# A change to a kernel

A Trainium2 kernel in raw Bass. Each change is traced through the code before it is run; then its result is given, and at the end why.

## The inputs

From the reference program:

~~~python
kernel_name = 'mk_cond_seq_d4_seqx_r8_79cba3'
~~~

The reference program's inputs, by name, type and shape:

~~~text
x: float32 [32, 128, 144]
cond_1152: float32 [32, 144]
L0_cond_P: float32 [144, 64]
L0_cond_W: float32 [2016, 144]
L0_cond_b: float32 [2016]
L1_cond_qkv_w: float32 [144, 432]
L1_cond_qkv_b: float32 [432]
L1_cond_proj_w: float32 [144, 144]
L1_cond_proj_b: float32 [144]
L1_cond_fc1_w: float32 [144, 576]
L1_cond_fc1_b: float32 [576]
L1_cond_fc2_w: float32 [576, 144]
L1_cond_fc2_b: float32 [144]
L1_cond_ada_w: float32 [144, 864]
L1_cond_ada_b: float32 [864]
L2_cond_g1: float32 [1]
L2_cond_g2: float32 [1]
L2_cond_qkv_w: float32 [432, 144]
L2_cond_qkv_b: float32 [432]
L2_cond_qg: float32 [1]
L2_cond_kg: float32 [1]
L2_cond_proj_w: float32 [144, 144]
L2_cond_proj_b: float32 [144]
L2_cond_fc1_w: float32 [576, 144]
L2_cond_fc1_b: float32 [576]
L2_cond_fc2_w: float32 [144, 576]
L2_cond_fc2_b: float32 [144]
L2_cond_ada_w: float32 [864, 144]
L2_cond_ada_b: float32 [864]
L3_cond_w_adaln: float32 [144, 864]
L3_cond_b_adaln: float32 [864]
L3_cond_w_qkv: float32 [144, 432]
L3_cond_b_qkv: float32 [432]
L3_cond_w_proj: float32 [144, 144]
L3_cond_b_proj: float32 [144]
L3_cond_w_gate: float32 [144, 4]
L3_cond_w1: float32 [4, 144, 576]
L3_cond_b1: float32 [4, 576]
L3_cond_w2: float32 [4, 576, 144]
L3_cond_b2: float32 [4, 144]
~~~

## The kernel

This version passes the check below. Parts that the changes do not touch are left out, as marked.

~~~python
from contextlib import ExitStack
import numpy as np
import concourse.bass as bass
from concourse import mybir
F32 = mybir.dt.float32
BF16 = mybir.dt.bfloat16
F32R = mybir.dt.float32r
ACT = mybir.ActivationFunctionType
ALU = mybir.AluOpType
AX = mybir.AxisListType
P = 128
B = 32
T = 128
D = 144
DT = D - P
H = 16
DH = D // H
HID = 4 * D
MT = 5
HL = HID - 4 * P
R = 64
E = 4
L = 3
G = 4
PAIRS = B // 2
# ... lines 26 to 28 left out
SM = DH ** -0.5
# ... lines 30 to 32 left out
SPLIT_QKV_W = [0, 3 * D, 3 * D]
MAIN_W = [QKV_W[l] + D + GATE_W[l] + EXPERTS[l] * 4 * D for l in range(L)]
TAIL_W = [QKV_W[l] + D + GATE_W[l] for l in range(L)]
# ... lines 36 to 42 stand in the diff
            return ctx.enter_context(nc.sbuf_tensor(name, shape, dt))
        def sem(name):
            return ctx.enter_context(nc.semaphore(name))
        bank = [ctx.enter_context(nc.psum_tensor(f"bank{i}", [P, 512], F32)) for i in range(8)]
        x_all = sb("x_all", [P, B, D])
        ident = sb("ident", [P, P])
        identb = sb("identb", [P, P], BF16)
        w_main = [sb(f"w_main{l}", [P, MAIN_W[l]]) for l in range(L)]
        w_tail = [sb(f"w_tail{l}", [DT + 1, TAIL_W[l]]) for l in range(L)]
        w_last = [sb(f"w_last{l}", [HL + 1, LAST_W[l]]) for l in range(L)]
        w_hi = [sb(f"w_hi{l}", [P, SPLIT_W[l]], F32R) for l in range(L)]
        w_lo = [sb(f"w_lo{l}", [P, SPLIT_W[l]], F32R) for l in range(L)]
        w_st = [sb(f"w_st{l}", [P, SPLIT_W[l]], F32R) for l in range(L)]
        mod = sb("mod", [P, L, 4, B])
        modt = sb("modt", [P, L, 4, B])
        mean_all = sb("mean_all", [P, B])
        rstd_all = sb("rstd_all", [P, B])
# ... lines 60 to 66 left out
        consts_in = sem("consts_in")
        w_in = [sem(f"w_in{l}") for l in range(L)]
        ones_ready = sem("ones_ready")
        gates_in = sem("gates_in")
# ... lines 71 to 78 left out
        with adapter:
            def asb(name, shape, dt=F32):
                return adapter.enter_context(nc.sbuf_tensor(name, shape, dt))
            qt = asb("qt", [P, D])
            u0 = asb("u0", [P, R])
            u1 = asb("u1", [DT, R])
            ex = asb("ex", [P, PAIRS, R])
            ey = asb("ey", [P, PAIRS, R])
            with ExitStack() as c:
# ... lines 88 to 122 left out
                with nc.Block() as block:
                    @block.sync
                    def _(sp):
# ... lines 126 to 147 left out
                    def _(act):
                        act.dma_start(sk0[:, :], t["skew"][0:P]).then_inc(skew_in, 16)
                        act.dma_start(sk1[:, :], t["skew"][P:]).then_inc(skew_in, 16)
                        act.wait_ge(cond_in, 16)
                        nc.scalar.activation(th[:, :], cond[:, :], ACT.Tanh, scale=0.5).then_inc(th_done, 1)
                        for l in range(L):
                            act.dma_start(w_main[l][:, :], t[f"main{l}"]).then_inc(w_in[l], 16)
                            act.dma_start(w_tail[l][:, :], t[f"tail{l}"]).then_inc(w_in[l], 16)
                            act.dma_start(w_last[l][:, :], t[f"last{l}"]).then_inc(w_in[l], 16)
                        for g in range(L * 2):
                            act.wait_ge(gate_mm, g + 1)
                            f = ACT.Tanh if g // 2 == 1 else ACT.Copy
                            nc.scalar.activation(gates[:, g, :], bank[2 + g // 3][0:B, (g % 3) * D:(g % 3 + 1) * D], f).then_inc(gate_ev, 1)
                        for n in range(0, 8, 2):
                            act.wait_ge(raw_mm, n + 1)
                            nc.scalar.copy(araw[:, n * 512:(n + 1) * 512], bank[4 + n % 4][0:B, :]).then_inc(raw_ev_act, 1)
                    @block.vector
                    def _(dve):
# ... lines 166 to 186 left out
                        nc.vector.scalar_tensor_tensor(out=ex[:, :, :], in0=ex[:, :, :], scalar=2.0 ** -DOUBLINGS,
                                                       in1=sign[:, :].unsqueeze(1).to_broadcast([P, PAIRS, R]), op0=ALU.mult, op1=ALU.mult).then_inc(mod_ev, 1)
                        dve.wait_ge(mod_ev, 9)
                    @block.tensor
                    def _(pe):
                        pe.wait_ge(sil_done, 1)
                        nc.tensor.transpose(bank[0][:, 0:B], sil[:, 0:P], ident[0:B, 0:B])
                        nc.tensor.transpose(bank[0][0:DT, B:2 * B], sil[:, P:D], ident[0:B, 0:B]).then_inc(sct_done, 1)
                        pe.wait_ge(sc_done, 2)
                        pe.wait_ge(ada_in, 64)
                        for l in range(L):
                            for w, col in enumerate((0, 1, 3, 4)):
# ... lines 199 to 202 left out
                                last = nc.tensor.matmul(bank[1][:, o:o + B], adat1[:, l, w, :], sc1[:, :], start=False, stop=True)
                        last.then_inc(ada_done, 1)
                        for g in range(L * 2):
# ... lines 206 to 210 left out
                            last = nc.tensor.matmul(bank[2 + g // 3][0:B, o:o + D], sc1[:, :], ada1[:, g // 2, col * D:(col + 1) * D], start=False, stop=True)
                            if g % 3 == 2:
                                last.then_inc(gate_mm, 3)
                        pe.wait_ge(skew_in, 32)
                        for n in range(8):
                            if n >= 4:
                                pe.wait_ge(raw_ev_dve if n % 2 else raw_ev_act, (n - 4) // 2 + 1)
# ... lines 218 to 223 stand in the diff
                def tsem(name):
                    return c.enter_context(nc.semaphore(name))
                vs = tsb("vs", [R, R, D])
# ... lines 227 to 241 left out
                with nc.Block() as block:
                    @block.sync
                    def _(sp):
                        for l in range(L):
                            sp.dma_start(w_raw[l][:, 0, :], t[f"split{l}"]).then_inc(w_in[l], 16)
                            sp.dma_start(w_raw[l][:, 1, :], t[f"stack{l}"]).then_inc(w_in[l], 16)
                    @block.gpsimd
                    def _(pool):
                        for k in range(R):
                            pool.wait_ge(nrm2_done, k + 1)
                            pool.wait_ge(ones_ready, 1)
                            nc.gpsimd.tensor_tensor(nrm, nrm2, phalf[0:R, :], ALU.pow).then_inc(nrm_done, 1)
                    @block.tensor
                    def _(pe):
                        for k in range(R):
                            pe.wait_ge(reduced, k + 1)
                            nc.tensor.matmul(bank[k % 2][0:R, 0:D], ident[0:R, k:k + 1].to_broadcast([R, R]), qa[:, :], start=True, stop=True).then_inc(row_done, 1)
                        pe.wait_ge(back, 2 * R + 3)
                        nc.tensor.transpose(bank[0][:, 0:R], qt[0:R, 0:P], ident[0:R, 0:R])
                        nc.tensor.transpose(bank[0][0:DT, R:2 * R], qt[0:R, P:D], ident[0:R, 0:R]).then_inc(ut_mm, 1)
                    @block.vector
                    def _(dve):
# ... lines 264 to 293 left out
                        nc.vector.memset(qt[:, :], 0.0).then_inc(back, 1)
                        dve.wait_ge(back, R + 1)
                        nc.vector.tensor_copy(qt[0:R, 0:R], ident[0:R, 0:R]).then_inc(back, 1)
                        for i in range(R):
                            k = R - 1 - i
                            dve.wait_ge(back, R + 2 + i)
                            nc.vector.tensor_tensor(junk[:, :], vs[:, k, :], qt[0:R, :], ALU.mult).then_inc(chain, 1)
# ... lines 301 to 305 left out
                            nc.vector.scalar_tensor_tensor(out=qt[0:R, :], in0=vs[:, k, :], scalar=coef, in1=qt[0:R, :], op0=ALU.mult, op1=ALU.add).then_inc(back, 1)
                        dve.wait_ge(back, 2 * R + 2)
                        nc.vector.tensor_copy(qt[R:P, :], qt[0:R, :]).then_inc(back, 1)
                        dve.wait_ge(ut_mm, 1)
# ... lines 310 to 315 stand in the diff
                def tsem(name):
                    return c.enter_context(nc.semaphore(name))
                a2, a4, a6, poly = (tsb(n, [P, PAIRS, R]) for n in ("a2", "a4", "a6", "poly"))
# ... lines 319 to 321 left out
                HALF = PAIRS // 2
# ... lines 323 to 326 left out
                with nc.Block() as block:
                    @block.scalar
                    def _(act):
                        for l in range(L):
                            act.wait_ge(w_in[l], W_LOADED)
                            nc.scalar.copy(w_hi[l][:, :], w_raw[l][:, 0, :]).then_inc(hi_done, 1)
                            nc.scalar.copy(w_st[l][:, :], w_raw[l][:, 1, :]).then_inc(hi_done, 1)
                    @block.gpsimd
                    def _(pool):
                        for l in range(L):
                            pool.wait_ge(hi_done, 2 * l + 2)
                            if l:
                                pool.wait_ge(lo_done, 3 * l)
                            nc.gpsimd.tensor_tensor(w_lo[l][:, :], w_raw[l][:, 0, :], w_hi[l][:, :], ALU.subtract).then_inc(lo_done, 1)
                            for i, r in enumerate((slice(32, 64), slice(96, 128))):
                                pool.wait_ge(lo_done, 3 * l + 1 + i)
                                nc.gpsimd.tensor_tensor(w_st[l][r, :], w_raw[l][r, 1, :], w_st[l][r, :], ALU.subtract).then_inc(lo_done, 1)
                        pool.wait_ge(lo_done, 3 * L)
                    @block.tensor
                    def _(pe):
                        def product(lhs, rhs, h, dst):
                            for q in range(HALF):
                                for half in range(2):
                                    rows = slice(half * R, (half + 1) * R)
                                    last = nc.tensor.matmul(bank[dst][rows, q * R:(q + 1) * R], lhs[rows, h * HALF + q, :], rhs[rows, h * HALF + q, :],
# ... lines 352 to 367 left out
                    def _(dve):
# ... lines 369 to 388 left out
                        for h in range(2):
                            dve.wait_ge(prod_done, 7 + h)
                            dve.wait_ge(term, 5)
                            nc.vector.tensor_tensor(halves(a4, h), halves(ex, h), bank[2 + h][:, :], ALU.subtract).then_inc(evac_done, 1)
                        dve.wait_ge(evac_done, 9)
                        nc.vector.tensor_tensor(ex[:, :, :], a2[:, :, :], a4[:, :, :], ALU.add).then_inc(evac_done, 1)
                        nc.vector.tensor_tensor(ey[:, :, :], a2[:, :, :], a4[:, :, :], ALU.subtract).then_inc(term, 1)
                        dve.wait_ge(term, 6)
                        for s in range(DOUBLINGS):
                            for h in range(2):
                                dve.wait_ge(prod_done, 8 + 4 * s + 2 * h + 2)
                                for m, b in ((ex, 0), (ey, 1)):
                                    if s == 0 and h == 0 and b == 0:
                                        dve.wait_ge(evac_done, 10)
                                    elif s:
                                        dve.wait_ge(evac_done, 10 + 4 * s - 4 + 2 * h + 1 + b)
# ... lines 405 to 410 stand in the diff
                def tsem(name):
                    return c.enter_context(nc.semaphore(name))
# ... lines 413 to 415 left out
                xt1 = tsb("xt1", [DT, 2, 2 * T])
# ... lines 417 to 428 left out
                with nc.Block() as block:
                    @block.gpsimd
                    def _(pool):
                        def stage(q, u):
                            nc.gpsimd.tensor_copy(xc[:, u, :, :], x_all[:, bass.ds(q * 2, 2), :]).then_inc(staged, 1)
                            nc.gpsimd.tensor_copy(yc[:, u, :], ey[:, q, :]).then_inc(staged, 1)
                        stage(0, 0)
                        stage(1, 1)
                        with nc.gpsimd.Fori(1, PAIRS // 2) as i:
                            for u in range(2):
                                pool.wait_ge(ones_ready, 1)
                                pool.wait_ge(x_done, i * 2 - 1 + u)
                                stage(i * 2 + u, u)
                    @block.tensor
                    def _(pe):
                        with nc.tensor.Fori(0, PAIRS // 2) as i:
                            for u in range(2):
# ... lines 446 to 449 left out
                                for s in range(2):
                                    last = nc.tensor.transpose(bank[1][0:DT, s * T:(s + 1) * T], xc[:, u, s, P:D], ident[:, :])
# ... lines 452 to 457 left out
                                for s in range(2):
                                    h = slice(s * R, (s + 1) * R)
                                    nc.tensor.matmul(bank[2][h, 0:T], u0[:, :], xt0[:, u, s * T:(s + 1) * T], start=True, stop=False)
                                    last = nc.tensor.matmul(bank[2][h, 0:T], u1[:, :], xt1[:, u, s * T:(s + 1) * T], start=False, stop=True)
                                last.then_inc(z_mm, 1)
                                pe.wait_ge(z_done, n + 1)
                                for s in range(2):
                                    h = slice(s * R, (s + 1) * R)
                                    last = nc.tensor.matmul(bank[4 + s][:, 0:D], zt[h, u, :], bm[h, u, :], start=True, stop=True)
                                last.then_inc(rot_mm, 1)
                    @block.scalar
                    def _(act):
                        with nc.scalar.Fori(0, PAIRS // 2) as i:
                            for u in range(2):
                                n = i * 2 + u
                                act.wait_ge(z_mm, n + 1)
                                nc.scalar.copy(zt[:, u, :], bank[2][:, 0:T])
                                nc.scalar.copy(bm[:, u, :], bank[3][:, 0:D]).then_inc(z_done, 1)
                    @block.vector
                    def _(dve):
                        with nc.vector.Fori(0, PAIRS // 2) as i:
                            for u in range(2):
# ... lines 480 to 482 left out
                                nc.vector.tensor_copy(xt1[:, u, :], bank[1][0:DT, 0:2 * T]).then_inc(xt_done, 1)
                                dve.wait_ge(rot_mm, n + 1)
                                for s in range(2):
                                    seq = n * 2 + s
                                    last = nc.vector.tensor_tensor(x_all[:, seq, :], xc[:, u, s, :], bank[4 + s][:, 0:D], ALU.add)
                                last.then_inc(x_done, 1)
                                dve.wait_ge(ones_ready, 1)
                                dve.wait_ge(x_done, n + 1)
                                nc.vector.bn_stats(stats[:, 0, :], x_all[:, n * 2, :])
                                nc.vector.bn_stats(stats[:, 1, :], x_all[:, n * 2 + 1, :]).then_inc(st_done, 1)
# ... lines 493 to 497 left out
                                nc.vector.tensor_copy(mean_all[:, bass.ds(n * 2, 2)], aggr[:, :, 0])
                                nc.vector.tensor_scalar(var_all[:, bass.ds(n * 2, 2)], aggr[:, :, 1], 1e-6, None, ALU.add).then_inc(rs_done, 1)
                        dve.wait_ge(rs_done, PAIRS)
        gate_all = sb("gate_all", [P, 2, B, D])
        with nc.Block() as block:
            @block.sync
            def _(sp):
                load_gates(sp, 0)
                load_gates(sp, 1)
            @block.gpsimd
# ... lines 508 to 513 stand in the diff
                dve.wait_ge(ms, count + 1)
                nc.vector.tensor_scalar(var_all[:, bass.ds(b, 1)], both[:, 1:2], 1e-24 / D, None, ALU.max).then_inc(done, 1)
            else:
                nc.vector.tensor_copy(mean_all[:, bass.ds(b, 1)], both[:, 0:1])
                nc.vector.tensor_scalar(var_all[:, bass.ds(b, 1)], both[:, 1:2], 1e-6, None, ALU.add).then_inc(done, 1)
        with ExitStack() as c:
            def tsb(name, shape, dt=F32):
                return c.enter_context(nc.sbuf_tensor(name, shape, dt))
            turned = nc.dram_tensor("turned", [B, H, T, DH], F32, kind="Internal").ap()
            hn = tsb("h_hn", [P, 2, D])
            ht0 = tsb("h_ht0", [P, 2, T])
            ht1 = tsb("h_ht1", [DT + 1, 2, T])
            qkv = tsb("h_qkv", [P, 2, 3 * D])
            qk_prod = tsb("h_qk_prod", [P, H, H, DH])
            score = tsb("h_score", [P, 2, H, H])
            top = tsb("h_top", [P, H])
            prob = tsb("h_prob", [P, 2, H, H])
            rsum = tsb("h_rsum", [P, 2, H])
            pv_prod = tsb("h_pv_prod", [P, 2, H, H, DH])
            out_h = tsb("h_out", [P, 2, D])
            y = tsb("h_y", [P, 2, D])
            at0 = tsb("h_at0", [P, 2, T])
            at1 = tsb("h_at1", [DT + 1, 2, T])
            upd = tsb("h_upd", [P, 2, D])
            names = ("set hn_done ht_mm ht_done qkv_mm qkv_done qk_done score_done max_done sub_done exp_done sum_done rsum_done pv_done "
                     "pvsum_mm out_done turn_out turn_in y_mm y_done proj_mm upd_done x_new stat_done aggr_done var_new rstd_new").split()
            S = {k: sem("h_" + k) for k in names}
            b_tp, b_mm, b_sum, b_ty, b_pj = bank[0:5]
            def drive(eng, step):
                step(-1, 1, middle=False, sums=False, last=False)
                step(0, 0, sums=False, last=False)
                step(1, 1, last=False)
# ... lines 546 to 551 left out
                step(B - 1, 1, front=False)
                step(B, 0, front=False, middle=False)
                step(B + 1, 1, front=False, middle=False, sums=False)
            with nc.Block() as block:
                @block.tensor
# ... lines 557 to 566 stand in the diff
                                pe.wait_ge(S["out_done"], b - 1)
# ... lines 568 to 606 stand in the diff
                    def step(b, u, front=True, middle=True, sums=True, last=True):
                        w = 1 - u
                        if middle:
                            pool.wait_ge(S["exp_done"], b + 1)
                            if sums and last:
                                pool.wait_ge(S["pvsum_mm"], b - 1)
                            nc.gpsimd.tensor_tensor(pv_prod[:, u, :, :, :], prob[:, u, :, :].rearrange("p h k -> p k h").unsqueeze(3).to_broadcast([P, H, H, DH]),
                                                    qkv[:, u, 2 * D:3 * D].rearrange("p (k d) -> p k d", d=DH).unsqueeze(2).to_broadcast([P, H, H, DH]), ALU.mult).then_inc(S["pv_done"], 1)
                        if last:
                            pool.wait_ge(S["var_new"], b - 1)
                            nc.gpsimd.tensor_tensor(rstd_all[:, bass.ds(b - 2, 1)], var_all[:, bass.ds(b - 2, 1)], mhalf[:, :], ALU.pow).then_inc(S["rstd_new"], 1)
                    drive(nc.gpsimd, step)
                    pool.wait_ge(S["rstd_new"], B)
                @block.sync
                def _(sp):
                    def step(b, u, front=True, middle=True, sums=True, last=True):
                        if not sums:
                            return
                        w = 1 - u
                        sp.wait_ge(S["out_done"], b)
                        sp.dma_start(turned[b - 1].rearrange("h t d -> t h d"), out_h[:, w, :].rearrange("p (h d) -> p h d", d=DH)).then_inc(S["turn_out"], 16)
                        sp.wait_ge(S["turn_out"], b * 16)
                        sp.dma_start(y[:, w, :], turned[b - 1].rearrange("h t d -> (h t d)").rearrange("(p q) -> p q", q=D)).then_inc(S["turn_in"], 16)
                    drive(nc.sync, step)
                @block.vector
                def _(dve):
                    def step(b, u, front=True, middle=True, sums=True, last=True):
                        w = 1 - u
                        nb = b + 1
                        if front:
                            nc.vector.tensor_scalar(hn[:, w, :], x_all[:, nb, :], mean_all[:, bass.ds(nb, 1)], rstd_all[:, bass.ds(nb, 1)], ALU.subtract, ALU.mult).then_inc(S["hn_done"], 1)
                        if middle:
                            dve.wait_ge(S["qkv_done"], b + 1)
                            heads = qkv[:, u, :].rearrange("p (s h d) -> p s h d", s=3, d=DH)
                            nc.vector.tensor_tensor(qk_prod[:, :, :, :], heads[:, 0].unsqueeze(2).to_broadcast([P, H, H, DH]),
                                                    heads[:, 1].unsqueeze(1).to_broadcast([P, H, H, DH]), ALU.mult).then_inc(S["qk_done"], 1)
                        if front:
                            dve.wait_ge(S["ht_mm"], b + 2)
                            nc.vector.tensor_scalar(ht0[:, w, :], b_tp[:, 0:T], mod[:, 0, 1, bass.ds(nb, 1)], mod[:, 0, 0, bass.ds(nb, 1)], ALU.mult, ALU.add).then_inc(S["ht_done"], 1)
                            nc.vector.tensor_scalar(ht1[0:DT, w, :], b_tp[0:DT, T:2 * T], modt[0:DT, 0, 1, bass.ds(nb, 1)], modt[0:DT, 0, 0, bass.ds(nb, 1)], ALU.mult, ALU.add).then_inc(S["ht_done"], 1)
                        if middle:
                            dve.wait_ge(S["qk_done"], b + 1)
                            nc.vector.tensor_reduce(score[:, u, :, :], qk_prod[:, :, :, :], AX.X, ALU.add).then_inc(S["score_done"], 1)
                            dve.wait_ge(S["score_done"], b + 1)
# ... lines 651 to 663 stand in the diff
                            nc.vector.tensor_tensor(upd[:, u, :], b_pj[:, 0:D], gate_all[:, 0, pb, :], ALU.mult).then_inc(S["upd_done"], 1)
                            dve.wait_ge(S["upd_done"], b - 1)
                            nc.vector.tensor_tensor(x_all[:, pb, :], x_all[:, pb, :], upd[:, u, :], ALU.add).then_inc(S["x_new"], 1)
                            dve.wait_ge(ones_ready, 1)
                            dve.wait_ge(S["x_new"], b - 1)
                            nc.vector.bn_stats(stats[:, u, :], x_all[:, pb, :]).then_inc(S["stat_done"], 1)
                            dve.wait_ge(ones_ready, 1)
                            dve.wait_ge(S["stat_done"], b - 1)
# ... lines 672 to 677 stand in the diff
                            dve.wait_ge(S["sum_done"], b + 1)
                            nc.vector.reciprocal(rsum[:, u, :], rsum[:, u, :]).then_inc(S["rsum_done"], 1)
                    nc.vector.memset(ht1[:, :, :], 1.0).then_inc(S["set"], 1)
                    nc.vector.memset(at1[:, :, :], 1.0).then_inc(S["set"], 1)
                    dve.wait_ge(S["set"], 2)
# ... lines 683 to 688 stand in the diff
        S = {k: sem("a_" + k) for k in names}
        bank_hs = [bank[0:2], bank[2:4]]
        b_t, b_mm, b_tp, b_ov = bank[4], bank[5], bank[6], bank[7]
# ... lines 692 to 694 left out
        def attention(l):
            with ExitStack() as c:
# ... lines 697 to 717 left out
                rsum = tsb(f"a{l}_rsum", [P, H])
                at = tsb(f"a{l}_at", [P, 2, D])
                at0 = tsb(f"a{l}_at0", [P, T])
                at1 = tsb(f"a{l}_at1", [DT + 1, T])
                upd = tsb(f"a{l}_upd", [P, 2, D])
                with nc.Block() as block:
                    @block.vector
                    def _(dve):
                        nc.vector.memset(hn_st[:, :, :, :], 0.0).then_inc(S["set_done"], 1)
                        nc.vector.memset(at1[:, :], 1.0).then_inc(S["set_done"], 1)
                        nc.vector.memset(va[:, :, :, :], 0.0).then_inc(S["set_done"], 1)
                        nc.vector.memset(stack[:, :, :, :], 0.0).then_inc(S["set_done"], 1)
                        for s in range(2):
                            nc.vector.tensor_scalar(gq[:, s * H:(s + 1) * H], gain[:, 2 + s:3 + s].to_broadcast([P, H]), DH ** 0.5, None, ALU.mult).then_inc(S["set_done"], 1)
                        dve.wait_ge(S["set_done"], 8 * (l - 1) + 6)
                        nc.vector.memset(va[:, :, :, DH:DH + 1], 1.0).then_inc(S["set_done"], 1)
                        nc.vector.memset(stack[:, 2, :, PIECES * DH:PIECES * DH + 2], 1.0).then_inc(S["set_done"], 1)
                        dve.wait_ge(S["set_done"], 8 * l)
# ... lines 736 to 756 left out
                with nc.Block() as block:
                    @block.sync
                    def _(sp):
                        load_gates(sp, 2 * l + 1)
                    @block.tensor
                    def _(pe):
# ... lines 763 to 809 left out
                                nc.tensor.matmul(b_mm[:, 0:3 * D], hi[:, 1, :], w_st[l][:, wq], start=False, stop=True).then_inc(S["qkv_mm"], 1)
# ... lines 811 to 851 left out
                                nc.tensor.matmul(b_mm[:, 0:D], at1[:, :], wp1, start=False, stop=True).then_inc(S["proj_mm"], 1)
                        drive(nc.tensor, step)
                    @block.scalar
                    def _(act):
# ... lines 856 to 912 left out
                    def _(pool):
# ... lines 914 to 939 left out
                    def _(dve):
# ... lines 941 to 954 left out
                                nc.vector.tensor_scalar(ht[:, 0, :], b_t[:, 0:T], mod[:, l, 1, bass.ds(b + 2, 1)], mod[:, l, 0, bass.ds(b + 2, 1)], ALU.mult, ALU.add).then_inc(S["ht_done"], 1)
                                nc.vector.tensor_scalar(ht[:, 1, :], b_t[:, T:2 * T], modt[:, l, 1, bass.ds(b + 2, 1)], modt[:, l, 0, bass.ds(b + 2, 1)], ALU.mult, ALU.add).then_inc(S["ht_done"], 1)
# ... lines 957 to 1002 left out
                                nc.vector.tensor_tensor(upd[:, u, :], b_mm[:, 0:D], gate_all[:, 0, b - 2, :], ALU.mult).then_inc(S["upd_done"], 1)
# ... lines 1004 to 1018 left out
        def mlp(l):
            experts = E if l == 2 else 1
# ... lines 1021 to 1027 left out
            with ExitStack() as c:
# ... lines 1029 to 1051 left out
                def drive(eng, step):
# ... lines 1053 to 1060 left out
                    step(groups - 1, 1, second=False, front=False)
                    step(groups, 0, second=False, front=False, products=False)
                def width(m):
                    return P if m < MT - 1 else HL
                with nc.Block() as block:
                    @block.tensor
                    def _(pe):
                        def step(g, u, second=True, front=True, products=True, stats_of_last=True):
                            n = g + base
                            w = 1 - u
                            def fc1(e):
                                for m in range(MT):
# ... lines 1073 to 1079 stand in the diff
                                    nc.tensor.matmul(dst, w_hi[l][:, c], hi[:, u, 0, :], start=True, stop=False)
                                    nc.tensor.matmul(dst, w_lo[l][:, c], hi[:, u, 0, :], start=False, stop=False)
# ... lines 1082 to 1090 stand in the diff
                                        wt = w_main[l][:, off2 + (e * 4 + m) * D:off2 + (e * 4 + m + 1) * D] if m < MT - 1 else w_last[l][:, e * D:(e + 1) * D]
                                        mm = nc.tensor.matmul(b_fc2[s // 2][:, (s % 2) * D:(s % 2 + 1) * D], hid[0:k, e % 2 if experts > 1 else u, m, s * T:(s + 1) * T], wt,
                                                              start=(m == 0), stop=(m == MT - 1))
                                    if s % 2:
                                        mm.then_inc(S["fc2_mm"], 1)
                            def transposes():
                                pe.wait_ge(S["hn_done"], n * 2 * G + 6 * G)
                                if front:
                                    pe.wait_ge(S["h_done"], n * 2 * G + 4 * G)
                                for s in range(G):
                                    nc.tensor.transpose(b_h0[:, s * T:(s + 1) * T], hn[:, s, 0:P], ident[:, :])
                                for s in range(G):
                                    if s == 0 and l == 2 and front:
                                        pe.wait_ge(S["lg_done"], n + 2)
                                    mm = nc.tensor.transpose(b_h1[:, s * T:(s + 1) * T], hn_st[:, s, :, :].rearrange("p c f -> p (c f)"), ident[:, :])
                                mm.then_inc(S["h_mm"], 1)
                            def logits():
                                pe.wait_ge(S["set"], 2)
                                pe.wait_ge(S["h_done"], n * 2 * G + 4 * G)
                                for s in range(G):
                                    nc.tensor.matmul(b_lg[:, s * E:(s + 1) * E], h[:, 0, s * T:(s + 1) * T], w_main[2][:, off_gate:off2], start=True, stop=False)
                                    mm = nc.tensor.matmul(b_lg[:, s * E:(s + 1) * E], h[0:DT + 1, 1, s * T:(s + 1) * T], w_tail[2][:, off_gate:off2], start=False, stop=True)
                                mm.then_inc(S["lg_mm"], 1)
                            if products:
                                pe.wait_ge(S["lo_done"], 2 * n + 2)
                                fc1(0)
                                if experts > 1:
                                    fc1(1)
                            if front and l == 2:
                                logits()
                            if products and experts > 1:
# ... lines 1122 to 1125 left out
                            if products and experts > 1:
                                fc2(1)
                                fc1(3)
# ... lines 1129 to 1134 stand in the diff
                            return b_fc1[j]
                        drive(nc.tensor, step)
                    @block.scalar
                    def _(act):
                        def step(g, u, second=True, front=True, products=True, stats_of_last=True):
                            n = g + base
                            w = 1 - u
                            def high_parts():
                                act.wait_ge(S["h_done"], n * 2 * G + 4 * G)
                                nc.scalar.copy(hi[:, w, :, :], h[:, :, :]).then_inc(S["hi_done"], 1)
                            def routes():
                                act.wait_ge(S["route"], n + 2)
                                nc.scalar.activation(wts[:, w, :, :], lg[:, :, :], ACT.Exp).then_inc(S["exp_done"], 1)
                            if products:
                                for e in range(experts):
                                    for m in range(MT):
                                        tile = (n * experts + e) * MT + m
                                        j = (u * experts * MT + e * MT + m) % 4 if (2 * experts * MT) % 4 == 0 else (u * 2 + m) % 4
                                        if m == 0:
                                            if experts > 1 and (not isinstance(n, int) or n * experts + e >= 2):
                                                act.wait_ge(S["set"], 2)
                                                act.wait_ge(S["fc2_mm"], (n * experts + e) * 2 - 2)
# ... lines 1157 to 1159 left out
                                        nc.scalar.activation(hid[0:width(m), e % 2 if experts > 1 else u, m, :], b_fc1[j][0:width(m), :], gelu).then_inc(S["gelu_done"], 1)
# ... lines 1161 to 1170 left out
                    def _(pool):
                        def step(g, u, second=True, front=True, products=True, stats_of_last=True):
                            n = g + base
                            w = 1 - u
                            if front:
                                pool.wait_ge(S["hi_done"], n + 2)
                                nc.gpsimd.tensor_tensor(lo[:, w, :], h[:, 0, :], hi[:, w, 0, :], ALU.subtract).then_inc(S["lo_done"], 1)
                                pool.wait_ge(S["lo_done"], 2 * n + 3)
                                low = slice(2 * 32, P)
                                nc.gpsimd.tensor_tensor(hi[low, w, 1, :], h[low, 1, :], hi[low, w, 1, :], ALU.subtract).then_inc(S["lo_done"], 1)
                                pool.wait_ge(S["lo_done"], 2 * n + 4)
                            if stats_of_last and l < 2:
                                pool.wait_ge(S["var_new"], n * G)
                                nc.gpsimd.tensor_tensor(rstd_all[:, bass.ds((g - 1) * G, G)], var_all[:, bass.ds((g - 1) * G, G)], mhalf[:, :].to_broadcast([P, G]), ALU.pow).then_inc(S["rstd_new"], 1)
                        drive(nc.gpsimd, step)
                        if l < 2:
                            pool.wait_ge(S["rstd_new"], base + groups)
                    @block.sync
                    def _(sp):
                        if l < 2:
                            load_gates(sp, phase + 1)
                        else:
                            def step(g, u, second=True, front=True, products=True, stats_of_last=True):
                                n = g + base
                                if products:
                                    sp.wait_ge(S["x_new"], n + 1)
                                    sp.dma_start(t["out"][bass.ds(g * G, G)].rearrange("b t d -> t b d"), x_all[:, bass.ds(g * G, G), :]).then_inc(S["stored"], 16)
                            drive(nc.sync, step)
                            sp.wait_ge(S["stored"], groups * 16)
                    @block.vector
                    def _(dve):
                        def step(g, u, second=True, front=True, products=True, stats_of_last=True):
# ... lines 1203 to 1288 left out
                            if products:
                                take(experts - 1)
                                xs = x_all[:, bass.ds(g * G, G), :]
                                dve.wait_ge(S["upd_done"], (n * experts + experts) * 2)
                                if experts > 1:
# ... lines 1294 to 1296 left out
                        nc.vector.memset(hn_st[:, :, :, :], 0.0).then_inc(S["set"], 1)
                        nc.vector.memset(hid[:, :, MT - 1, :], 1.0).then_inc(S["set"], 1)
                        if l == 2:
                            nc.vector.memset(below[:, :, :], 0.0).then_inc(S["set"], 1)
                            dve.wait_ge(S["set"], 3)
                            for e in range(1, E):
                                nc.vector.memset(below[:, e, 0:e], 1.0).then_inc(S["set"], 1)
                            dve.wait_ge(S["set"], 3 + E - 1)
                        else:
                            dve.wait_ge(S["set"], 2 + 2 * (l == 1))
                        drive(nc.vector, step)
                        if l == 2:
# ... lines 1309 to 1318 stand in the diff
        return np.concatenate([w, b[None]], 0)
    def fc2(w, b):
        main = w[:4 * P].reshape(4, P, D).transpose(1, 0, 2).reshape(P, 4 * D)
# ... lines 1322 to 1342 left out
    for l in range(L):
        for w, col in enumerate((0, 1, 3, 4)):
            last = np.zeros((D + 1, DT + 1), np.float32)
# ... lines 1346 to 1349 left out
    for l, (qkv, proj, fc1, f2) in enumerate((
        (wb(x["L1_cond_qkv_w"], x["L1_cond_qkv_b"]), wb(x["L1_cond_proj_w"], x["L1_cond_proj_b"]),
         [wb(x["L1_cond_fc1_w"], x["L1_cond_fc1_b"])], [fc2(x["L1_cond_fc2_w"], x["L1_cond_fc2_b"])]),
        (wb(x["L2_cond_qkv_w"].T, x["L2_cond_qkv_b"]), wb(x["L2_cond_proj_w"].T, x["L2_cond_proj_b"]),
         [wb(x["L2_cond_fc1_w"].T, x["L2_cond_fc1_b"])], [fc2(x["L2_cond_fc2_w"].T, x["L2_cond_fc2_b"])]),
        (wb(x["L3_cond_w_qkv"], x["L3_cond_b_qkv"]), wb(x["L3_cond_w_proj"], x["L3_cond_b_proj"]),
# ... lines 1356 to 1376 left out
~~~

## The check

Each version is built for the chip and then run in the instruction-level simulator with its race detector on. The run must end, and the outputs must be finite and agree with the reference within bounds. A version can fail by a data race, a semaphore race, a deadlock, NaN or inf, wrong values, a read of memory that it has not written, or a refusal by the build. The simulator fills memory that was never written with NaN and refuses most reads of bytes that still belong to an earlier tile.

## Change 1, to the kernel above

~~~diff
--- before.py
+++ after.py
@@ -36,7 +36,7 @@
 SPLIT_W = [SPLIT_QKV_W[l] + EXPERTS[l] * HID for l in range(L)]
 LAST_W = [D, D, E * D]
 W_LOADED = 5 * 16
-def program(nc, t):
+def program(nc, t, stop=99):
     ctx = ExitStack()
     with ctx:
         def sb(name, shape, dt=F32):
@@ -218,6 +218,16 @@
                             nc.tensor.matmul(bank[4 + n % 4][0:B, :], sc0[:, :], sk0[:, n * 512:(n + 1) * 512], start=True, stop=False)
                             nc.tensor.matmul(bank[4 + n % 4][0:B, :], sc1[:, :], sk1[:, n * 512:(n + 1) * 512], start=False, stop=True).then_inc(raw_mm, 1)
             w_raw = [asb(f"w_raw{l}", [P, 2, SPLIT_W[l]]) for l in range(L)]
+            if stop == 0:
+                with nc.Block() as block:
+                    @block.sync
+                    def _(sp):
+                        sp.dma_start(t["dbg"][0:P, 0:PAIRS * R], ex[:, :, :].rearrange("p a b -> p (a b)")).then_inc(consts_in, 16)
+                        sp.dma_start(t["dbg"][0:P, 2048:2048 + L * 4 * B], mod[:, :, :, :].rearrange("p a b c -> p (a b c)")).then_inc(consts_in, 16)
+                        sp.wait_ge(consts_in, 16 * 10)
+                        for l in range(L):
+                            sp.wait_ge(w_in[l], W_LOADED)
+                return
             with ExitStack() as c:
                 def tsb(name, shape, dt=F32):
                     return c.enter_context(nc.sbuf_tensor(name, shape, dt))
@@ -310,6 +320,16 @@
                         nc.vector.tensor_copy(u0[:, :], bank[0][:, 0:R]).then_inc(ut_mm, 1)
                         nc.vector.tensor_copy(u1[:, :], bank[0][0:DT, R:2 * R]).then_inc(ut_mm, 1)
                         dve.wait_ge(ut_mm, 3)
+            if stop == 1:
+                with nc.Block() as block:
+                    @block.sync
+                    def _(sp):
+                        sp.dma_start(t["dbg"][0:P, 0:D], qt[:, :]).then_inc(consts_in, 16)
+                        sp.dma_start(t["dbg"][0:P, 256:256 + R], u0[:, :]).then_inc(consts_in, 16)
+                        sp.wait_ge(consts_in, 16 * 10)
+                        for l in range(L):
+                            sp.wait_ge(w_in[l], W_LOADED)
+                return
             with ExitStack() as c:
                 def tsb(name, shape, dt=F32):
                     return c.enter_context(nc.sbuf_tensor(name, shape, dt))
@@ -405,6 +425,16 @@
                                     nc.vector.scalar_tensor_tensor(out=halves(m, h), in0=halves(m, h), scalar=2.0, in1=bank[4 * (s % 2) + 2 * h + b][:, :],
                                                                    op0=ALU.mult, op1=ALU.add).then_inc(evac_done, 1)
                         dve.wait_ge(evac_done, 10 + 4 * DOUBLINGS)
+            if stop == 2:
+                with nc.Block() as block:
+                    @block.sync
+                    def _(sp):
+                        sp.dma_start(t["dbg"][0:P, 0:PAIRS * R], ex[:, :, :].rearrange("p a b -> p (a b)")).then_inc(consts_in, 16)
+                        sp.dma_start(t["dbg"][0:P, PAIRS * R:2 * PAIRS * R], ey[:, :, :].rearrange("p a b -> p (a b)")).then_inc(consts_in, 16)
+                        sp.wait_ge(consts_in, 16 * 10)
+                        for l in range(L):
+                            sp.wait_ge(w_in[l], W_LOADED)
+                return
             with ExitStack() as c:
                 def tsb(name, shape, dt=F32):
                     return c.enter_context(nc.sbuf_tensor(name, shape, dt))
@@ -508,6 +538,17 @@
             def _(pool):
                 nc.gpsimd.tensor_tensor(rstd_all[:, :], var_all[:, :], mhalf[:, :].to_broadcast([P, B]), ALU.pow).then_inc(ones_ready, 1)
                 pool.wait_ge(ones_ready, 6)
+        if stop == 3:
+            with nc.Block() as block:
+                @block.sync
+                def _(sp):
+                    sp.dma_start(t["out"].rearrange("b t d -> t b d"), x_all[:, :, :]).then_inc(consts_in, 16)
+                    sp.dma_start(t["dbg"][0:P, 0:B], mean_all[:, :]).then_inc(consts_in, 16)
+                    sp.dma_start(t["dbg"][0:P, B:2 * B], rstd_all[:, :]).then_inc(consts_in, 16)
+                    sp.wait_ge(consts_in, 16 * 11)
+                    for l in range(L):
+                        sp.wait_ge(w_in[l], W_LOADED)
+            return
         def variance(dve, rms, both, b, done, ms, count):
             if rms:
                 nc.vector.scalar_tensor_tensor(out=both[:, 1:2], in0=both[:, 0:1], scalar=both[:, 0:1], in1=both[:, 1:2], op0=ALU.mult, op1=ALU.add).then_inc(ms, 1)
@@ -557,10 +598,27 @@
                 def _(pe):
                     def step(b, u, front=True, middle=True, sums=True, last=True):
                         w = 1 - u
+                        if last:
+                            pe.wait_ge(S["turn_in"], (b - 1) * 16)
+                            nc.tensor.transpose(b_ty[:, 0:T], y[:, u, 0:P], ident[:, :])
+                            nc.tensor.transpose(b_ty[0:DT, T:2 * T], y[:, u, P:D], ident[:, :]).then_inc(S["y_mm"], 1)
                         if front:
                             pe.wait_ge(S["hn_done"], b + 2)
                             nc.tensor.transpose(b_tp[:, 0:T], hn[:, w, 0:P], ident[:, :])
                             nc.tensor.transpose(b_tp[0:DT, T:2 * T], hn[:, w, P:D], ident[:, :]).then_inc(S["ht_mm"], 1)
+                        if last:
+                            pe.wait_ge(S["y_done"], b * 2 - 2)
+                            if not isinstance(b, int) or b > 2:
+                                pe.wait_ge(S["upd_done"], b - 2)
+                            nc.tensor.matmul(b_pj[:, 0:D], at0[:, u, :], w_main[0][:, 3 * D:4 * D], start=True, stop=False)
+                            nc.tensor.matmul(b_pj[:, 0:D], at1[:, u, :], w_tail[0][:, 3 * D:4 * D], start=False, stop=True).then_inc(S["proj_mm"], 1)
+                        if front:
+                            pe.wait_ge(S["set"], 2)
+                            pe.wait_ge(S["ht_done"], b * 2 + 4)
+                            if middle:
+                                pe.wait_ge(S["qkv_done"], b + 1)
+                            nc.tensor.matmul(b_mm[:, 0:3 * D], ht0[:, w, :], w_main[0][:, 0:3 * D], start=True, stop=False)
+                            nc.tensor.matmul(b_mm[:, 0:3 * D], ht1[:, w, :], w_tail[0][:, 0:3 * D], start=False, stop=True).then_inc(S["qkv_mm"], 1)
                         if sums:
                             pe.wait_ge(S["pv_done"], b)
                             if last:
@@ -568,39 +626,22 @@
                             for k in range(H):
                                 mm = nc.tensor.matmul(b_sum[:, 0:D], ident[:, :], pv_prod[:, w, k, :, :].rearrange("p h d -> p (h d)"), start=(k == 0), stop=(k == H - 1))
                             mm.then_inc(S["pvsum_mm"], 1)
-                        if last:
-                            pe.wait_ge(S["turn_in"], (b - 1) * 16)
-                            nc.tensor.transpose(b_ty[:, 0:T], y[:, u, 0:P], ident[:, :])
-                            nc.tensor.transpose(b_ty[0:DT, T:2 * T], y[:, u, P:D], ident[:, :]).then_inc(S["y_mm"], 1)
-                        if front:
-                            pe.wait_ge(S["set"], 2)
-                            pe.wait_ge(S["ht_done"], b * 2 + 4)
-                            if middle:
-                                pe.wait_ge(S["qkv_done"], b + 1)
-                            nc.tensor.matmul(b_mm[:, 0:3 * D], ht0[:, w, :], w_main[0][:, 0:3 * D], start=True, stop=False)
-                            nc.tensor.matmul(b_mm[:, 0:3 * D], ht1[:, w, :], w_tail[0][:, 0:3 * D], start=False, stop=True).then_inc(S["qkv_mm"], 1)
-                        if last:
-                            pe.wait_ge(S["y_done"], b * 2 - 2)
-                            if not isinstance(b, int) or b > 2:
-                                pe.wait_ge(S["upd_done"], b - 2)
-                            nc.tensor.matmul(b_pj[:, 0:D], at0[:, u, :], w_main[0][:, 3 * D:4 * D], start=True, stop=False)
-                            nc.tensor.matmul(b_pj[:, 0:D], at1[:, u, :], w_tail[0][:, 3 * D:4 * D], start=False, stop=True).then_inc(S["proj_mm"], 1)
                     pe.wait_ge(w_in[0], W_LOADED)
                     drive(nc.tensor, step)
                 @block.scalar
                 def _(act):
                     def step(b, u, front=True, middle=True, sums=True, last=True):
                         w = 1 - u
+                        if last:
+                            act.wait_ge(S["y_mm"], b - 1)
+                            nc.scalar.copy(at0[:, u, :], b_ty[:, 0:T]).then_inc(S["y_done"], 1)
+                            nc.scalar.copy(at1[0:DT, u, :], b_ty[0:DT, T:2 * T]).then_inc(S["y_done"], 1)
                         if middle:
                             act.wait_ge(S["sub_done"], b + 1)
                             nc.scalar.activation(prob[:, u, :, :], score[:, u, :, :], ACT.Exp, scale=SM).then_inc(S["exp_done"], 1)
                         if front:
                             act.wait_ge(S["qkv_mm"], b + 2)
                             nc.scalar.copy(qkv[:, w, :], b_mm[:, 0:3 * D]).then_inc(S["qkv_done"], 1)
-                        if last:
-                            act.wait_ge(S["y_mm"], b - 1)
-                            nc.scalar.copy(at0[:, u, :], b_ty[:, 0:T]).then_inc(S["y_done"], 1)
-                            nc.scalar.copy(at1[0:DT, u, :], b_ty[0:DT, T:2 * T]).then_inc(S["y_done"], 1)
                     drive(nc.scalar, step)
                 @block.gpsimd
                 def _(pool):
@@ -651,13 +692,6 @@
                             nc.vector.tensor_reduce(top[:, :], score[:, u, :, :], AX.X, ALU.max).then_inc(S["max_done"], 1)
                             dve.wait_ge(S["max_done"], b + 1)
                             nc.vector.tensor_tensor(score[:, u, :, :], score[:, u, :, :], top[:, :].unsqueeze(2).to_broadcast([P, H, H]), ALU.subtract).then_inc(S["sub_done"], 1)
-                        if sums:
-                            dve.wait_ge(S["rsum_done"], b)
-                            dve.wait_ge(S["pvsum_mm"], b)
-                            if last:
-                                dve.wait_ge(S["turn_out"], (b - 1) * 16)
-                            nc.vector.tensor_tensor(out_h[:, w, :].rearrange("p (h d) -> p h d", d=DH), b_sum[:, 0:D].rearrange("p (h d) -> p h d", d=DH),
-                                                    rsum[:, w, :].unsqueeze(2).to_broadcast([P, H, DH]), ALU.mult).then_inc(S["out_done"], 1)
                         if last:
                             pb = b - 2
                             dve.wait_ge(S["proj_mm"], b - 1)
@@ -672,6 +706,13 @@
                             nc.vector.bn_aggr(aggr[:, u, :], stats[:, u, :]).then_inc(S["aggr_done"], 1)
                             dve.wait_ge(S["aggr_done"], b - 1)
                             variance(dve, False, aggr[:, u], pb, S["var_new"], None, b - 2)
+                        if sums:
+                            dve.wait_ge(S["rsum_done"], b)
+                            dve.wait_ge(S["pvsum_mm"], b)
+                            if last:
+                                dve.wait_ge(S["turn_out"], (b - 1) * 16)
+                            nc.vector.tensor_tensor(out_h[:, w, :].rearrange("p (h d) -> p h d", d=DH), b_sum[:, 0:D].rearrange("p (h d) -> p h d", d=DH),
+                                                    rsum[:, w, :].unsqueeze(2).to_broadcast([P, H, DH]), ALU.mult).then_inc(S["out_done"], 1)
                         if middle:
                             dve.wait_ge(S["exp_done"], b + 1)
                             nc.vector.tensor_reduce(rsum[:, u, :], prob[:, u, :, :], AX.X, ALU.add).then_inc(S["sum_done"], 1)
@@ -683,6 +724,17 @@
                     drive(nc.vector, step)
                     dve.wait_ge(S["var_new"], B)
                     dve.wait_ge(S["rsum_done"], B)
+        if stop == 4:
+            with nc.Block() as block:
+                @block.sync
+                def _(sp):
+                    sp.dma_start(t["out"].rearrange("b t d -> t b d"), x_all[:, :, :]).then_inc(consts_in, 16)
+                    sp.dma_start(t["dbg"][0:P, 0:B], mean_all[:, :]).then_inc(consts_in, 16)
+                    sp.dma_start(t["dbg"][0:P, B:2 * B], rstd_all[:, :]).then_inc(consts_in, 16)
+                    sp.wait_ge(consts_in, 16 * 11)
+                    for l in range(L):
+                        sp.wait_ge(w_in[l], W_LOADED)
+            return
         names = ("hn_done ht_mm ht_done qkv_mm qkv_done square_done ssum_done rq_done qkn_done high_done va_done rest_done "
                  "midp_done low_done hi_done lo_done qs_mm qs_done ks_mm ks_done s_mm max_done neg_done q2_mm q2_done st_mm exp_done "
                  "pv_mm ot_done back_mm rsum_done at_done at_mm at_ev proj_mm upd_done x_new stat_done aggr_done var_new rstd_new ms_done set_done").split()
@@ -1073,7 +1125,7 @@
                                     t_done = (n * experts + e) * MT + m
                                     if not isinstance(n, int) or t_done >= 4:
                                         pe.wait_ge(S["set"], 2)
-                                        pe.wait_ge(S["gelu_done"], t_done - 3)
+                                        pe.wait_ge(S["gelu_done"], t_done - 3 + WARM)
                                     o = off1 + e * HID + m * P
                                     dst = b_fc1_of(t_done_mod(g, u, e, m))[0:width(m), :]
                                     c = slice(o, o + width(m))
@@ -1082,9 +1134,9 @@
                                     nc.tensor.matmul(dst, w_hi[l][:, c], lo[:, u, :], start=False, stop=False)
                                     nc.tensor.matmul(dst, w_st[l][:, c], hi[:, u, 1, :], start=False, stop=True).then_inc(S["fc1_mm"], 1)
                             def fc2(e):
-                                pe.wait_ge(S["gelu_done"], (n * experts + e + 1) * MT)
+                                pe.wait_ge(S["gelu_done"], (n * experts + e + 1) * MT + WARM)
                                 if not isinstance(n, int) or n or e:
-                                    pe.wait_ge(S["upd_done"], (n * experts + e) * 2)
+                                    pe.wait_ge(S["upd_done"], (n * experts + e) * 2 + WARM2)
                                 for s in range(G):
                                     for m in range(MT):
                                         k = P if m < MT - 1 else HL + 1
@@ -1129,6 +1181,7 @@
                                 fc2(2)
                             if products:
                                 fc2(experts - 1)
+                        WARM = WARM2 = 0
                         def t_done_mod(g, u, e, m):
                             return (u * experts * MT + e * MT + m) % 4 if (2 * experts * MT) % 4 == 0 else (u * 2 + m) % 4
                         def b_fc1_of(j):
@@ -1309,10 +1362,29 @@
                             dve.wait_ge(S["x_new"], groups)
                         else:
                             dve.wait_ge(S["var_new"], base * G + B)
+        def store_all(extra):
+            with nc.Block() as block:
+                @block.sync
+                def _(sp):
+                    sp.dma_start(t["out"].rearrange("b t d -> t b d"), x_all[:, :, :]).then_inc(consts_in, 16)
+                    sp.dma_start(t["dbg"][0:P, 0:B], mean_all[:, :]).then_inc(consts_in, 16)
+                    sp.dma_start(t["dbg"][0:P, B:2 * B], rstd_all[:, :]).then_inc(consts_in, 16)
+                    sp.wait_ge(consts_in, 16 * 11)
+                    sp.wait_ge(gates_in, 16 * extra)
+                    for l in range(L):
+                        sp.wait_ge(w_in[l], W_LOADED)
         mlp(0)
+        if stop == 5:
+            return store_all(3)
         attention(1)
+        if stop == 6:
+            return store_all(4)
         mlp(1)
+        if stop == 7:
+            return store_all(5)
         attention(2)
+        if stop == 8:
+            return store_all(6)
         mlp(2)
 def lay_out(x):
     def wb(w, b):
~~~

### Trace

1. The diff in order.
 - `program` gains `stop=99`.
 - Blocks for `stop` 0 to 4 store to `t["dbg"]` and `t["out"]` on `consts_in`, then return.
 - Layer 0, tensor engine: `step` goes from [hn transposes, sums, y transposes, qkv, proj] to [y transposes, hn transposes, proj, qkv, sums]. This touches `b_ty`, `b_tp`, `b_pj`, `b_mm`, `b_sum`.
 - Layer 0, scalar: the `at0`/`at1` copies move from the end of `step` to its start.
 - Layer 0, vector: the `out_h` product moves from before the `last` part to after it.
 - mlp: `+ WARM` and `+ WARM2` are added to three waits, with `WARM = WARM2 = 0`.
 - `store_all` and four `stop` tests are added.

2. The stubs. With `stop=99` none of `stop == 0` to `stop == 8` holds, so no added block is emitted, and `t["dbg"]` is only indexed inside them. `store_all` is defined but never called. `WARM = WARM2 = 0` stands in the tensor function ahead of `drive(nc.tensor, step)`, so the closures find it when they run and every wait value is unchanged. Nothing here alters the program, provided the caller leaves `stop` at its default.

3. Layout of one layer-0 step b, with u the slot of b and w = 1 - u. Front handles sequence b+1 in slot w, middle b in slot u, sums b-1 in slot w, last b-2 in slot u. The first trips are step(-1,1) front only, step(0,0) without sums and last, and step(1,1) without last.

4. Can the new order deadlock? Take step b = 5.
 - The tensor engine opens on `turn_in >= 64`, four sequences. The sync queue supplies these after `out_done` 4, which vector step 4 gives.
 - That product now follows the `last` part of vector step 4, which waits `proj_mm >= 3`. This comes from tensor step 4, ahead of its sums.
 - It also needs `pvsum_mm >= 4`, from the sums of tensor step 4. That step's qkv part needs `ht_done >= 12`, which vector step 4 gives before its `last` part, and `qkv_done >= 5`, which scalar step 3 gives.
 - Scalar step 5 opens on `y_mm >= 4`, given by the first transposes of tensor step 5. The proj part waits `y_done >= 8`, which these copies supply.
 - Pool step 5 waits `pvsum_mm >= 4`, from tensor step 4.
 Every wait points to an earlier place, so there is no cycle.

5. Banks.
 - `b_ty`: the transposes of step b+1 follow the proj part of step b, which waited `y_done >= b * 2 - 2`, so the scalar reads are over.
 - `b_pj`: the guard `upd_done >= b - 2` moved along with its matmuls.
 - `b_tp`: the qkv part of step b-1 waited `ht_done >= 2b + 2`, so both vector reads were done.
 - `b_mm`: `qkv_done >= b + 1` is still in front of it.
 - `b_sum`: `out_done >= b - 1` stays in the sums part, which covers the reads of steps 1 to b-1.
 No bank loses its guard.

6. Buffers around the moved parts.
 - `at0[:, u]` is rewritten at step b+2 after `y_mm`, whose transposes follow the step-b proj matmuls. The Trainium skill says MATMULs start and complete in program order.
 - `y[:, u]` is overwritten by the DMA of step b+1 after `out_done >= b + 1`. That vector instruction follows the `proj_mm >= b - 1` wait of vector step b, and so the y transposes.
 - `out_h[:, w]` keeps its `turn_out` wait.
 - `prob[:, u]` at step b was last read by pool for sequence b-2. The exponential waits `sub_done >= b + 1`, and vector step b-1 had waited `pvsum_mm >= b - 1`, which implies `pv_done >= b - 1`. That closes it.

7. The tensor sums part began with `pe.wait_ge(S["pv_done"], b)`, and it used to stand in front of the qkv matmuls. What else depended on that wait? Scalar front at step b runs `nc.scalar.copy(qkv[:, w, :], b_mm[:, 0:3 * D])` behind `act.wait_ge(S["qkv_mm"], b + 2)`. Slot w held sequence b-1. Pool at step b-1 (whose u is this w) reads `qkv[:, u, 2 * D:3 * D]` in the `pv_prod` product, which increments `pv_done` to b. Formerly `qkv_mm` reaching b+2 implied `pv_done >= b`, and so that the read had finished. Now the qkv matmuls are issued before the wait.

8. Does another path order that pool read before the scalar write? The first trip where it matters is step(1,1).
 - Pool step 0: after `exp_done >= 1`, reads `qkv[:, 0, 288:432]` and raises `pv_done` to 1.
 - Tensor step 1 before qkv: `hn_done >= 3`, `set >= 2`, `ht_done >= 6`, `qkv_done >= 2`. None comes from pool. `pv_done >= 1` is waited only afterwards.
 - Scalar step 1: `sub_done >= 2`, then `qkv_mm >= 3`, then the copy onto `qkv[:, 0, :]`.
 - Vector step 1 up to the subtraction waits on `qkv_done`, `ht_mm`, `qk_done`, `score_done`, `max_done`. Its `exp_done` wait in step 0 shows only that the pool may start. Vector's own `pvsum_mm` wait comes after the subtraction.
 So for step 1 no printed line orders the pool read before the scalar write.

9. A middle trip, b = 10. The write goes over sequence 9's slot. The tensor wait `turn_in >= 144` implies `out_done` 9, hence `pvsum_mm` 9, hence `pv_done` 9: sequences 0 to 8. Sequence 9 is the tenth, needing `pv_done >= 10`. Vector step 9's `pvsum_mm >= 9` likewise covers sequences 0 to 8 only. The gap repeats in every step that has front and sums, up to b = 30.

10. Could timing hide it? The pool product has 16·16·9 = 2304 elements per partition. By the Trainium skill's about 2.6 cycles per element at 1.2 GHz that is near 5 µs. Vector meanwhile runs a 2304-element product and a 2304-element reduction before `sub_done`, about the same length. The values may well survive, but the two accesses on different engines remain unordered, and a race detector judges that.

11. Weighing. The stubs, the banks and the absence of a cycle all hold. The fault is the lost implication from `pv_done` to `qkv_mm`: the scalar copy into `qkv[:, w, :]` is unordered with the pool's read of `qkv[:, u, 2 * D:3 * D]` for the earlier sequence, first at step 1. Wrong values would be a possible consequence, but the unordered access comes first. The expected failure is a data race on SBUF.

Verdict before the run: it fails with a data race (chance of passing: 4 in 100).

### Result

The version failed with a data race.

~~~text
RaceCondition: Single-core race (core 0)
WRITE(h_qkv) without proper synchronization with prior op READ(h_qkv) which is Pool instruction #112, but this WRITE is only synchronized with Pool instructions through #111.
Prior Instruction I-4426 :  PL TensorTensor wait:S[h_exp_done]>=1 out=[dt.float32@h_pv_prod_set:[[4608, 128], [1, 2304]]] in=[dt.float32@h_prob_set:[[512, 128], [1, 16], [16, 16], [0, 9]], dt.float32@h_qkv_set+288:[[864, 128], [9, 16], [0, 16], [1, 9]]] op=AluOpType.mult  update:S[h_pv_done]++1
Current Instruction I-4357 : ACT TensorCopy wait:S[h_qkv_mm]>=3 out=[dt.float32@h_qkv_set:[[864, 128], [1, 432]]] in=[dt.float32@bank1_set:[[512, 128], [1, 432]]]  update:S[h_qkv_done]++1
~~~

## Trying a fix

Steps 7 and 8 found it: Pool #112 is the `pv_prod` read of `h_qkv_set+288`, and ACT's copy, waiting only `h_qkv_mm` >= 3, overwrites that slot. The copy must itself wait `pv_done >= b`; this leaves the new tensor order intact. No other printed place lost this ordering.

~~~diff
--- before.py
+++ after.py
@@ -641,4 +641,6 @@
                             nc.scalar.activation(prob[:, u, :, :], score[:, u, :, :], ACT.Exp, scale=SM).then_inc(S["exp_done"], 1)
                         if front:
+                            if sums:
+                                act.wait_ge(S["pv_done"], b)
                             act.wait_ge(S["qkv_mm"], b + 2)
                             nc.scalar.copy(qkv[:, w, :], b_mm[:, 0:3 * D]).then_inc(S["qkv_done"], 1)
~~~

At step b the b-th `pv_done` is the Pool product of sequence b-1, the last reader of slot w, so the copy follows it. Steps -1 and 0 overwrite nothing and skip the wait. That product needs `exp_done` b and `pvsum_mm` b-2, both from earlier steps, so no cycle appears. Later Pool increments follow the counted ones in Pool order. The remaining risk is a second race hidden by the first; the other printed buffers and banks keep their guards. Chance of passing: 90 in 100.

The patched version passed the check.

The run confirms that the wait orders the scalar copy after the Pool read and that no second fault shows; the patched version was not run on a chip. The patch cures the fault. It holds the copy, and the scalar instructions behind it, until that Pool product is done. For the steps between the printed trips, the patch's count rests on the left-out lines of `drive`. "The copy must itself wait" is too strong: `pe.wait_ge(S["pv_done"], b)` ahead of the qkv matmuls would order it too, but would hold those matmuls back.

## Why change 1 failed

The rule, which the message applies to one pair, is that a write must be synchronized with every earlier read of the same bytes on another engine. Before the change the tensor engine's program order protected the copy: sums, with its `pv_done` wait, stood ahead of the qkv matmuls.

The Trainium skill's architecture page calls unsynced concurrent access to the same memory a real hazard, so a chip could feed the product wrong values.

The trace in hindsight. Step 7 decided it, by asking what else relied on the moved wait, and step 8 named the pair that the run reported. Step 9's count holds: nine finished outputs cover sequences 0 to 8, one short of the sequence being overwritten. Step 10's arithmetic recounts, but whether values survive was not run. The patched version's pass agrees with steps 4 to 6 on deadlock, banks and buffers in the simulator. In step 9, "up to b = 30" leans on the partly omitted `drive`, though the printed `step(B - 1, 1, front=False)` supports it.

To carry over. When reordering parts of a software-pipelined step on one engine, list each wait that used to precede a semaphore increment and no longer does, and check whether an access on another engine or by a DMA relied on that increment implying the wait.
